# A change to a kernel

A Trainium2 kernel in raw Bass. Each change is traced through the code before it is run; then its result is given, and at the end why.

## The inputs

From the reference program:

~~~python
kernel_name = 'mk_xattn_ffn_d1_seqx_r4_8cfda9'
~~~

The reference program's inputs, by name, type and shape:

~~~text
x: float32 [32, 112, 256]
ctx_1024: float32 [32, 375, 256]
mask_1x1xSxS2_fk1: float32 [1, 1, 112, 375]
L0_xattn_wq_w: float32 [256, 256]
L0_xattn_wq_b: float32 [256]
L0_xattn_wk_w: float32 [256, 256]
L0_xattn_wk_b: float32 [256]
L0_xattn_wv_w: float32 [256, 256]
L0_xattn_wv_b: float32 [256]
L0_xattn_wo_w: float32 [256, 256]
L0_xattn_wo_b: float32 [256]
L0_ffn_rms_w: float32 [256]
L0_ffn_gate_w: float32 [8, 256]
L0_ffn_W1: float32 [8, 256, 1024]
L0_ffn_b1: float32 [8, 1024]
L0_ffn_W2: float32 [8, 1024, 256]
L0_ffn_b2: float32 [8, 256]
~~~

## The kernel

This version passes the check below. Parts that the changes do not touch are left out, as marked.

~~~python
from contextlib import ExitStack
import concourse.bass as bass
from concourse import mybir
ALU = mybir.AluOpType
ACT = mybir.ActivationFunctionType
F32 = mybir.dt.float32
F16 = mybir.dt.float16
BF16 = mybir.dt.bfloat16
I32 = mybir.dt.int32
U32 = mybir.dt.uint32
AX_X = mybir.AxisListType.X
AX_XY = mybir.AxisListType.XY
P = 128
B, T, D = 32, 112, 256
S, CHUNKS = 375, 3
KEYS = CHUNKS * P
ROWS = tuple(min(P, S - c * P) for c in range(CHUNKS))
H = 16
DH = D // H
DT = D // P
HPT = H // DT
VW = DH + 1
QUAD = 4
QUADS = H // QUAD
UNITS = QUADS * CHUNKS
QROWS = T // QUADS
PROB_BUFFERS = 6
NEG_BIG = -1e9
EXPERTS, F = 8, 1024
FT = F // P
FFN_TILES = (B * T + EXPERTS * (P - 1)) // P
DIRECT = B // 2
GROUPS = ((0, 0), (0, 1), (1, 0), (1, 1))
PAIRS = P // (2 * DH)
SCALE_K, SCALE_Q, SCALE_V = 64.0, 64.0, 64.0
SCALE_SCORES = SCALE_K * SCALE_Q
SCALE_W, SCALE_X = 256.0, 64.0
PASSES = ((0, 0), (0, 1), (1, 0))
NO_TOKEN = 8192
ROUNDER = 1.5 * 2.0 ** 23
DOUBLES, SINGLES = 13, FFN_TILES - 2 * 13
UNITS_FFN = DOUBLES + SINGLES
XS_BUFFERS, OUT_BUFFERS, H_BANKS = 8, 4, 4
BANK = 512
ARENA_B = 18960
W_CHUNK = EXPERTS * DT * F // B
LN_EPS, RMS_EPS = 1e-5, 1e-6
PEELED_FIRST, UNROLL = 4, 2
def unit_tiles(u):
    return (2 * u, 2 * u + 1) if u < DOUBLES else (u + DOUBLES,)
def unit_chunks(u):
    return range(4 * u, 4 * u + 4) if u < DOUBLES else range(2 * (u + DOUBLES), 2 * (u + DOUBLES) + 2)
def tiles_through(u):
    return unit_tiles(u)[-1] + 1
def chunks_through(u):
    return unit_chunks(u)[-1] + 1
class Step:
    def __init__(self, base, i=0, in_loop=False):
        self.base, self.i, self.in_loop = base, i, in_loop
    def batch(self, lag):
        return self.i * UNROLL + (self.base - lag) if self.in_loop else self.base - lag
    def exists(self, lag):
        return self.in_loop or 0 <= self.base - lag < B
    def parity(self, lag):
        return (self.base - lag) % 2
    def half(self, lag):
        return self.i + (self.base - lag) // 2 if self.in_loop else (self.base - lag) // 2
def run_steps(eng, body, first=PEELED_FIRST, turn=None):
    last = first + (B - 2 - first) // UNROLL * UNROLL
    for s in range(-1, first):
        body(Step(s))
    for start, stop in ((first, last),) if turn is None else ((first, turn), (turn, last)):
        with eng.Fori(0, (stop - start) // UNROLL) as i:
            for k in range(UNROLL):
                body(Step(start + k, i, True))
    for s in range(last, B + 3):
        body(Step(s))
def wait_count(eng, sem, value):
    if not isinstance(value, int) or value > 0:
        eng.wait_ge(sem, value)
def wait_apart(eng, sem, value, passed):
    if not isinstance(value, int) or value > 0:
        eng.wait_ge(sem, value)
        eng.sem_inc(passed, 1)
def build(nc, x, ctx, mask, wq, bq, wk, bk, wv, bv, wo, bo, rms_w, gate_w, w1, b1, w2, b2, out):
    rows = nc.dram_tensor("rows", [T, B, 2 * D], F32).ap()
    score_rows = nc.dram_tensor("score_rows", [T, B], F32).ap()
    w2_spill = nc.dram_tensor("w2_spill", [P, B - DIRECT, 2, W_CHUNK], F16).ap()
    q_spill = [nc.dram_tensor(f"q_spill{i}", [2, P, DT * 2 * T], F16).ap() for i in range(2)]
    k_spill = [nc.dram_tensor(f"k_spill{i}", [2, P, DT * KEYS], F16).ap() for i in range(2)]
    with ExitStack() as stack:
        def sb(name, shape, dt=F32):
            return stack.enter_context(nc.sbuf_tensor(name, shape, dt))
        def sem(name):
            return stack.enter_context(nc.semaphore(name))
# ... lines 96 to 99 left out
        def carve(which, parts, *shape):
            n = 1
            for d in shape:
                n *= d
            n += n % 2
            if which == "a" and used["a"] + n > arena_a.shape[1]:
                which = "b"
            at = used[which]
            used[which] += n
            arena = arena_a if which == "a" else arena_b
            assert used[which] <= arena.shape[1], (which, used)
            n = 1
            for d in shape:
                n *= d
            flat = arena[0:parts, at:at + n]
            if len(shape) == 1:
                return flat
            names = "abcd"[:len(shape)]
            return flat.rearrange(f"p ({' '.join(names)}) -> p {' '.join(names)}",
                                  **{k: v for k, v in zip(names, shape)})
        ident = sb("ident", [P, P])
# ... lines 121 to 124 left out
        earlier = sb("earlier", [P, 2, EXPERTS * (B + 1)], BF16)
# ... lines 126 to 146 left out
        mask_bias = carve("a", T, S)
        mask_keys = carve("a", P, QUADS * CHUNKS * P // 2).bitcast(BF16).rearrange("p (g c k) -> p g c k", g=QUADS, c=CHUNKS)
        pair_rows = carve("a", P, 2)
        pair_keep = carve("a", P, 2, T)
# ... lines 151 to 157 left out
        x_in = [carve("a", T, D) for _ in range(2)]
        x_tail = carve("a", T, D)
        x_res = [carve("a", T, D) for _ in range(2)]
        xn = carve("a", T, D)
        xnT = carve("a", P, DT, T)
        q_split = carve("a", P, DT * T).bitcast(F16).rearrange("p (s j t) -> p s j t", s=2, j=DT)
        q_parts = [carve("a", P, 2 * DT * T).bitcast(F16).rearrange("p (s j a t) -> p s j a t", s=2, j=DT, a=2)
                   for _ in range(2)]
        k_parts = [carve("a", P, DT * KEYS).bitcast(F16).rearrange("p (s j k) -> p s j k", s=2, j=DT) for _ in range(2)]
        q_stack_words = [carve("a", P, PAIRS * DT * T) for _ in range(2)]
        q_stack = [words.bitcast(F16).rearrange("p (r j a t) -> p r j a t", r=PAIRS, j=DT, a=2)
                   for words in q_stack_words]
        ctx_in = [carve("b", P, CHUNKS, D) for _ in range(2)]
        ctx_parts = [carve("b", P, DT * KEYS).bitcast(F16).rearrange("p (s j k) -> p s j k", s=2, j=DT)
                     for _ in range(2)]
        k_stack_words = [carve("a", P, PAIRS * DT * KEYS // 2) for _ in range(2)]
        k_stack = [words.bitcast(F16).rearrange("p (r j k) -> p r j k", r=PAIRS, j=DT) for words in k_stack_words]
        wv_in = q_stack_words[0][:, 0:DT * D].rearrange("p (t d) -> p t d", t=DT)
        wq_in, wk_in = [words[:, 0:DT * D].rearrange("p (t d) -> p t d", t=DT) for words in k_stack_words]
        b1_rows = k_stack_words[0][0:EXPERTS * FT, DT * D:DT * D + P]
        gw_rows = k_stack_words[1][0:EXPERTS, DT * D:DT * D + D]
        keep_diagonal = q_stack_words[1][0:T, 0:T]
        keep_ones = q_stack_words[1][0:T, T:T + P]
        v_aug = [carve("b", P, CHUNKS, H, VW) for _ in range(2)]
        mask_rows = q_stack_words[1][:, 2 * P:2 * P + KEYS]
        probsT = [carve("b" if i < 2 else "a", P, QUAD * T) for i in range(PROB_BUFFERS)]
        masked_scores = [carve("ab"[i], T, (S + 1) // 2).bitcast(BF16)[:, 0:S] for i in range(2)]
        maxima = carve("a", T, P)
# ... lines 186 to 247 left out
            "p (b n) -> p b n", b=B)[:, :, 0:FFN_TILES]
        in_tile_of = carve("b", T, B * FFN_TILES).bitcast(BF16).rearrange("p (b s n) -> p b s n", b=B, s=2)
        at_place = carve("b", T, B * P // 2).bitcast(BF16).rearrange("p (b q) -> p b q", b=B)
        found_b = carve("b", P, FFN_TILES)
        gather_f = carve("b", P, FFN_TILES)
        scatter_f = carve("b", P, FFN_TILES)
        empty_f = carve("b", P, FFN_TILES)
        unit_cmp = carve("b", 1, UNITS_FFN, EXPERTS)
        unit_sum = carve("b", 1, UNITS_FFN)
        ps = stack.enter_context(nc.psum_tensor("ps", [P, 8, 512], F32))
        scoreT_bank = [ps[:, c, :] for c in range(CHUNKS)]
        shared_bank = [ps[:, CHUNKS + r, :] for r in range(QUAD)]
        proj_bank, ctx_bank = shared_bank[0:2], shared_bank[1:3]
        tail_bank, route_bank, max_bank = shared_bank[2], shared_bank[3], scoreT_bank[CHUNKS - 1]
        out_bank = ps[:, 7, :]
        rank_bank, count_bank, token_bank = ps[:, 0, :], ps[:, 1, :], ps[:, 2, :]
        constants = sem("constants")
        const_dve = sem("const_dve")
        mask_ready = sem("mask_ready")
        weights_loaded = sem("weights_loaded")
        setup_pe = sem("setup_pe")
        setup_copied = sem("setup_copied")
        ctx_loaded = [sem("ctx_loaded0"), sem("ctx_loaded1")]
        x_loaded = [sem("x_loaded0"), sem("x_loaded1")]
        x_tail_loaded = sem("x_tail_loaded")
        mask_cleared = sem("mask_cleared")
        mask_loaded = sem("mask_loaded")
        ln1_stats = sem("ln1_stats")
        ln1_mean = sem("ln1_mean")
        ln1_var = sem("ln1_var")
        rstd_ready = sem("rstd_ready")
        xn_ready = sem("xn_ready")
        res_ready = sem("res_ready")
        ctxT_ready = sem("ctxT_ready")
        ctx_high_ready = sem("ctx_high_ready")
        ctx_low_ready = sem("ctx_low_ready")
        keys_ready = sem("keys_ready")
        k_high_ready = sem("k_high_ready")
        k_low_ready = sem("k_low_ready")
        values_ready = sem("values_ready")
        values_copied = sem("values_copied")
        xnT_ready = sem("xnT_ready")
        xnT_copied = sem("xnT_copied")
        queries_ready = sem("queries_ready")
        q_high_ready = sem("q_high_ready")
        q_low_ready = sem("q_low_ready")
        q_parts_ready = sem("q_parts_ready")
        weights_high_ready = sem("weights_high_ready")
# ... lines 296 to 353 left out
        score_loaded = [sem(f"score_loaded{i}") for i in range(XS_BUFFERS)]
        out_ready = sem("out_ready")
        out_stored = [sem(f"out_stored{i}") for i in range(OUT_BUFFERS)]
        dve_passed = sem("dve_passed")
        sp_passed = sem("sp_passed")
        pool_passed = sem("pool_passed")
        block = stack.enter_context(nc.Block())
        N_WEIGHTS = 12
        Q_MOVED, K_MOVED = 16 * len(GROUPS), 16 * len(GROUPS)
        N_CONST_POOL = 2
        N_CONST_DVE = 27
        N_SETUP_COPIED = 6
        CTX_LOADED = 16 * 2
        @block.sync
        def _(sp):
            def load_batch(b, parity):
                sp.dma_start(ctx_in[parity][:, 0:CHUNKS - 1], ctx[bass.ds(b, 1), 0:(CHUNKS - 1) * P].rearrange(
                    "o (c k) d -> k (o c) d", c=CHUNKS - 1)).then_inc(ctx_loaded[parity], 16)
                sp.dma_start(ctx_in[parity][0:ROWS[-1], CHUNKS - 1], ctx[bass.ds(b, 1), (CHUNKS - 1) * P:S].rearrange(
                    "o k d -> k (o d)")).then_inc(ctx_loaded[parity], 16)
                sp.dma_start(x_in[parity], x[bass.ds(b, 1)].rearrange(
                    "o t d -> t (o d)")).then_inc(x_loaded[parity], 16)
            sp.sem_inc(w2_spilled, 16)
            load_batch(0, 0)
            for dst, src in ((wk_in, wk), (wv_in, wv), (wq_in, wq), (wo_sb, wo)):
                sp.dma_start(dst, src.rearrange("(t p) n -> p t n", p=P)).then_inc(weights_loaded, 16)
            sp.dma_start(bv_cols, bv.rearrange("(t p) -> p t", p=P),
                         allow_slow_non_contiguous=True).then_inc(weights_loaded, 16)
            sp.dma_start(mask_bias, mask.rearrange("a b t s -> (a b t) s")).then_inc(weights_loaded, 16)
            sp.dma_start(bvo, bo.partition_broadcast(T)).then_inc(weights_loaded, 16)
            sp.dma_start(rms_cols, rms_w.rearrange("(t p) -> p t", p=P),
                         allow_slow_non_contiguous=True).then_inc(weights_loaded, 16)
# ... lines 386 to 392 left out
            def step(st):
                if st.exists(0):
                    b, par = st.batch(0), st.parity(0)
                    wait_apart(sp, scoresT_ready, UNITS * (b - 1) if st.in_loop or b > 1 else 0, sp_passed)
                    wait_apart(sp, k_spilled, 16 * (b + 1), sp_passed)
                    for g, (part, _) in enumerate(GROUPS):
                        sp.dma_start(k_stack[par][32 * g:32 * g + 32].rearrange("p r j k -> p r (j k)"),
                                     k_spill[par][part].rearrange("(r i) n -> i r n", r=PAIRS)
                                     ).then_inc(k_stacked[par], 16)
                    wait_apart(sp, q_spilled, 16 * (b + 1), sp_passed)
                    for g, (_, part) in enumerate(GROUPS):
                        sp.dma_start(q_stack[par][32 * g:32 * g + 32].rearrange("p r j a t -> p r (j a t)"),
                                     q_spill[par][part].rearrange("(r i) n -> i r n", r=PAIRS)
                                     ).then_inc(q_stacked[par], 16)
                if st.exists(0) and st.exists(-2):
                    wait_apart(sp, ctxT_ready, DT * (st.batch(0) + 1), sp_passed)
                    wait_apart(sp, xn_ready, st.batch(0) + 1, sp_passed)
                    load_batch(st.batch(-2), st.parity(-2))
                if st.exists(1):
                    b = st.batch(1)
                    wait_apart(sp, res_ready, b, sp_passed)
                    sp.dma_start(x_tail, x[bass.ds(b, 1)].rearrange("o t d -> t (o d)")).then_inc(x_tail_loaded, 16)
                    if st.base - 1 >= DIRECT:
                        wait_apart(sp, w2_split_ready, b + 1, sp_passed)
                        sp.dma_start(w2_spill[:, bass.ds(b - DIRECT, 1), :, :].rearrange("p o s n -> p s (o n)"),
                                     w2_split).then_inc(w2_spilled, 16)
                if st.exists(-1):
                    b, par = st.batch(-1), st.parity(-1)
                    wait_apart(sp, w2_split_ready, b - 1 if st.in_loop or b > 1 else 0, sp_passed)
                    cols = slice(par * W_CHUNK, (par + 1) * W_CHUNK)
                    sp.dma_start(w_in[0][par], w1.rearrange("e (t p) f -> (e t) p f", p=P)[
                        bass.ds(st.half(-1), 1), :, cols].rearrange("o p f -> p (o f)")).then_inc(w_staged[par], 16)
                    sp.dma_start(w_in[1][par].rearrange("p (f d) -> p f d", d=D),
                                 w2.rearrange("e (f p) d -> (e f) p d", p=P)[
                        bass.ds(b * (W_CHUNK // D), W_CHUNK // D)].rearrange("f p d -> p f d")
                                 ).then_inc(w_staged[par], 16)
                    wait_apart(sp, k_stacked[par], K_MOVED * st.half(-1), sp_passed)
                    wait_apart(sp, k_low_ready, DT * (b + 1), sp_passed)
                    sp.dma_start(k_spill[par].rearrange("s p n -> p s n"),
                                 k_parts[par].rearrange("p s j k -> p s (j k)")).then_inc(k_spilled, 16)
                    wait_apart(sp, q_stacked[par], Q_MOVED * st.half(-1), sp_passed)
                    wait_apart(sp, q_parts_ready, 2 * (b + 1), sp_passed)
                    sp.dma_start(q_spill[par].rearrange("s p n -> p s n"),
                                 q_parts[par].rearrange("p s j a t -> p s (j a t)")).then_inc(q_spilled, 16)
                if st.exists(3):
                    wait_apart(sp, centred_ready, st.batch(3) + 1, sp_passed)
                    sp.dma_start(rows[:, bass.ds(st.batch(3), 1), :].rearrange("t o d -> t (o d)"),
                                 row_tile[st.parity(3)]).then_inc(rows_spilled[st.parity(3)], 16)
# ... lines 441 to 460 left out
        def _(pool):
            pool.memset(ident[:, :], 0.0).then_inc(constants, 1)
            pool.wait_ge(constants, 1)
            pool.affine_select(out=ident[:, :], in_=ident[:, :], compare_op=ALU.not_equal, fill=1.0,
# ... lines 465 to 467 left out
            def queries_rstd(b):
                wait_count(pool, xn_ready, b)
                pool.wait_ge(ln1_mean, b + 1)
                pool.tensor_tensor(var1, mv1[:, 1:2], eps_ln, ALU.add).then_inc(ln1_var, 1)
                pool.wait_ge(ln1_var, b + 1)
                pool.tensor_tensor(rstd, var1, minus_half, ALU.pow).then_inc(rstd_ready, 1)
            def split_w1(st):
# ... lines 475 to 477 left out
                scale = w1_scale[:, bass.ds(st.half(0), 1)].to_broadcast([P, W_CHUNK])
                pool.wait_ge(w_staged[par], 32 * (st.half(0) + 1))
                wait_apart(pool, w2_split_ready, b, pool_passed)
                pool.tensor_tensor(w_scaled, w_in[0][par], scale, ALU.mult).then_inc(w1_scaled, 1)
# ... lines 482 to 497 left out
            def mask_queries(st):
                b, par = st.batch(-1), st.parity(-1)
                wait_count(pool, q_spilled, 16 * (b - 1) if st.in_loop or b > 1 else 0)
                wait_count(pool, scores_ready, QUADS * (b - 1) if st.in_loop or b > 1 else 0)
                rows = pair_keep.unsqueeze(1).to_broadcast([P, DT, 2, T])
                for part in range(2):
                    pool.wait_ge(q_low_ready if part else q_high_ready, DT * (b + 1))
                    pool.tensor_tensor(q_parts[par][:, part], q_split[:, part].unsqueeze(2).to_broadcast([P, DT, 2, T]),
                                       rows, ALU.mult).then_inc(q_parts_ready, 1)
            def residual(st):
                b, par = st.batch(1), st.parity(1)
                pool.wait_ge(x_tail_loaded, 16 * (b + 1))
                wait_count(pool, x1_ready, b - 1 if st.in_loop or b > 1 else 0)
                pool.tensor_tensor(x_res[par], x_tail, bvo, ALU.add).then_inc(res_ready, 1)
            def routed_factor(st):
                b = st.batch(2)
                wait_count(pool, centred_ready, b)
                pool.wait_ge(ln2_mean, b + 1)
                pool.tensor_tensor(var2, mv2[:, 1:2], eps_two, ALU.add).then_inc(ln2_var, 1)
                pool.wait_ge(ln2_var, b + 1)
                pool.tensor_tensor(ln2, var2, minus_half, ALU.pow).then_inc(ln2_rstd, 1)
            def route_constants():
                done = [0]
                def then(instruction):
                    done[0] += 1
                    instruction.then_inc(route_const, 1)
                    pool.wait_ge(route_const, done[0])
                def numbers(dst, pattern, base=0, per_partition=0):
                    parts, n = dst.shape[0], 1
                    for d in dst.shape[1:]:
                        n *= d
                    stage = w_scaled[0:parts, 0:n].bitcast(I32)
                    if len(dst.shape) == 3:
                        stage = stage.rearrange("p (a b) -> p a b", a=dst.shape[1])
                    then(pool.iota(stage, pattern=pattern, base=base, channel_multiplier=per_partition))
                    then(pool.tensor_copy(dst, stage))
# ... lines 534 to 589 left out
            def token(t, which):
                return bass.IndirectOffsetOnAxis(ap=tokens[:, t, which:which + 1], axis=0)
# ... lines 592 to 602 left out
            def scatter(t):
                pool.wait_ge(out_ready, t + 1)
                pool.indirect_dma_start(out=out.rearrange("b t d -> (b t) d"), out_offset=token(t, 1),
                                        in_=out_rows[t % OUT_BUFFERS], in_offset=None, bounds_check=B * T - 1,
                                        oob_is_err=False).then_inc(out_stored[t % OUT_BUFFERS], 16)
# ... lines 608 to 613 left out
        def _(act):
# ... lines 615 to 619 left out
            for t in range(DT):
                nc.scalar.activation(gw_sb[:, t], tail_bank[:, t * EXPERTS:(t + 1) * EXPERTS], ACT.Copy,
                                     scale=rms_cols[:, t:t + 1]).then_inc(setup_copied, 1)
            nc.scalar.activation(b1_sb[:, :, :].rearrange("p e f -> p (e f)"),
                                 tail_bank[:, DT * EXPERTS:DT * EXPERTS + EXPERTS * FT], ACT.Copy
                                 ).then_inc(setup_copied, 1)
            def exponentials(st, quad, chunks):
                b = st.batch(1)
                wait_count(act, pv_done, QUADS * b + quad - 1)
                for c in chunks:
                    n, u = ROWS[c], CHUNKS * quad + c
                    act.wait_ge(scoresT_ready, UNITS * b + u + 1)
                    nc.scalar.activation(probsT[u % PROB_BUFFERS][0:n], scoreT_bank[c][0:n, 0:QUAD * T], ACT.Exp,
                                         scale=1.0 / SCALE_SCORES).then_inc(probs_ready, 1)
            def context_high(b, par, j):
                act.wait_ge(ctxT_ready, DT * b + j + 1)
                wait_count(act, values_ready, 2 * (b - 1) if not isinstance(b, int) or b > 1 else 0)
                nc.scalar.activation(ctx_parts[par][:, 0, j, 0:S], ctx_bank[j][:, 0:S], ACT.Copy
                                     ).then_inc(ctx_high_ready, 1)
            def keys_high(b, par, j):
                act.wait_ge(keys_ready, DT * b + j + 1)
                wait_count(act, k_spilled, 16 * (b - 1) if not isinstance(b, int) or b > 1 else 0)
                wait_count(act, scores_ready, QUADS * (b - 1) if not isinstance(b, int) or b > 1 else 0)
                nc.scalar.activation(k_parts[par][:, 0, j, 0:S], proj_bank[j][:, 0:S], ACT.Identity,
                                     bias=bk_sb[:, j:j + 1]).then_inc(k_high_ready, 1)
            def queries_high(b):
                act.wait_ge(queries_ready, b + 1)
                wait_count(act, q_parts_ready, 2 * b)
                for j in range(DT):
                    nc.scalar.activation(q_split[:, 0, j], proj_bank[0][:, j * T:(j + 1) * T], ACT.Identity,
                                         bias=bq_sb[:, j:j + 1]).then_inc(q_high_ready, 1)
            def copy_values(b, par, i):
                act.wait_ge(values_ready, 2 * b + i + 1)
                wait_count(act, pv_done, QUADS * (b - 1) if not isinstance(b, int) or b > 1 else 0)
                n, rows = (2, P) if i == 0 else (1, ROWS[-1])
                nc.scalar.activation(v_aug[par][0:rows, 2 * i:2 * i + n, :, 0:DH],
                                     proj_bank[1 - i][0:rows, 0:n * D].rearrange("p (c h d) -> p c h d", c=n, h=H),
                                     ACT.Copy, scale=1.0 / SCALE_V).then_inc(values_copied, 1)
            def copy_heads(st):
                b = st.batch(2)
                act.wait_ge(pv_done, QUADS * (b + 1))
                wait_count(act, heads_ready, b)
                nc.scalar.activation(oT, out_bank[:, 0:4 * T].rearrange("p (g t) -> p g t", g=4),
                                     ACT.Copy).then_inc(out_copied, 1)
            def copy_queries_in(b):
                act.wait_ge(xnT_ready, b + 1)
                wait_count(act, queries_ready, b)
                nc.scalar.activation(xnT, proj_bank[0][:, 0:DT * T].rearrange("p (j t) -> p j t", j=DT),
                                     ACT.Copy).then_inc(xnT_copied, 1)
            def copy_attention(st):
                b = st.batch(2)
                act.wait_ge(attT_ready, b + 1)
                wait_count(act, wo_ready, b)
                nc.scalar.activation(attT, tail_bank[:, 0:DT * T].rearrange("p (j t) -> p j t", j=DT),
                                     ACT.Copy).then_inc(attT_copied, 1)
            def copy_routed(st):
                b = st.batch(3)
                act.wait_ge(xrT_ready, b + 1)
                wait_count(act, gate_ready, b)
                nc.scalar.activation(xrT, route_bank[:, 0:DT * T].rearrange("p (j t) -> p j t", j=DT),
                                     ACT.Copy).then_inc(xrT_copied, 1)
            def copy_gate(st):
                b = st.batch(3)
                act.wait_ge(gate_ready, b + 1)
                nc.scalar.activation(gate_logits[:, bass.ds(b, 1), :].rearrange("p o e -> p (o e)"),
                                     route_bank[0:T, 0:EXPERTS], ACT.Copy).then_inc(gate_copied, 1)
            def step(st):
                if st.exists(2):
# ... lines 688 to 704 left out
                if st.exists(1):
                    exponentials(st, 2, (0, 1, 2))
                if st.exists(-1):
                    queries_high(st.batch(-1))
                if st.exists(3):
                    copy_routed(st)
                if st.exists(1):
                    exponentials(st, 3, (0, 1, 2))
                if st.exists(0):
                    copy_values(st.batch(0), st.parity(0), 1)
                if st.exists(-2):
                    for j in range(DT):
                        context_high(st.batch(-2), st.parity(-2), j)
                if st.exists(3):
                    copy_gate(st)
            for j in range(DT):
                context_high(0, 0, j)
            run_steps(act, step)
            act.wait_ge(logits_centred, 1)
            nc.scalar.activation(gate_exp, gate_exp, ACT.Exp).then_inc(gate_exp_ready, 1)
            def rows_high(u):
                n = P * len(unit_tiles(u))
                act.wait_ge(xsT_ready, u + 1)
                if u >= 2:
                    act.wait_ge(h_ready, chunks_through(u - 2))
                nc.scalar.activation(x_parts[u % 2][:, 0, :, 0:n], ps[:, 0, 0:DT * n].rearrange("p (j t) -> p j t", j=DT),
                                     ACT.Copy, scale=SCALE_X).then_inc(x_high_ready, 1)
            def activate(u):
                n = P * len(unit_tiles(u))
                e = act.value_load(unit_expert[0:1, u:u + 1], min_val=0, max_val=EXPERTS - 1)
                for q, g in enumerate(unit_chunks(u)):
# ... lines 736 to 738 left out
                    for i in range(BANK // n):
                        last = nc.scalar.activation(
                            h_act[g % H_BANKS][:, i * n:(i + 1) * n], ps[:, 1 + g % H_BANKS, i * n:(i + 1) * n], ACT.Silu,
                            bias=b1_sb[:, bass.ds(e, 1), q * (BANK // n) + i], scale=1.0 / (SCALE_W * SCALE_X))
                    last.then_inc(h_activated, 1)
            act.wait_ge(route, N_ROUTE)
# ... lines 745 to 750 left out
        def _(pe):
            pe.wait_ge(constants, N_CONST_POOL)
            pe.wait_ge(weights_loaded, 16 * N_WEIGHTS)
            for j in range(DT):
                mm = pe.transpose(tail_bank[:, j * EXPERTS:(j + 1) * EXPERTS], gw_rows[:, j * P:(j + 1) * P],
                                  ident[0:EXPERTS, 0:EXPERTS])
            mm = pe.transpose(tail_bank[:, DT * EXPERTS:DT * EXPERTS + EXPERTS * FT], b1_rows,
                              ident[0:EXPERTS * FT, 0:EXPERTS * FT])
            mm.then_inc(setup_pe, 1)
            pe.wait_ge(const_dve, N_CONST_DVE)
            for j in range(DT):
                mm = pe.matmul(proj_bank[0][0:T, 0:D], bv_rep[:, j, :], wo_sb[:, j, :], start=j == 0, stop=j == DT - 1)
            mm.then_inc(setup_pe, 1)
            pe.matmul(proj_bank[1][:, 0:T], keep_ones, keep_diagonal, start=True, stop=True).then_inc(setup_pe, 1)
            pe.wait_ge(setup_copied, N_SETUP_COPIED)
            def bank_free(st, quad, r):
                if st.exists(0):
                    pe.wait_ge(max_ready, H * st.batch(0) + QUAD * quad + r + 1)
            def scores(st, quad):
                b, par = st.batch(0), st.parity(0)
                j, a = quad // 2, quad % 2
                if quad == 0:
                    pe.wait_ge(q_parts_ready, 2 * b + 1)
                    pe.wait_ge(k_low_ready, DT * (b + 1))
                    wait_count(pe, values_copied, 2 * b)
                    if st.exists(-1):
                        pe.wait_ge(ctx_low_ready, DT * (b + 2))
                    if st.exists(4):
                        wait_count(pe, gate_copied, st.batch(3))
                elif quad == 1:
                    if st.exists(-1):
                        pe.wait_ge(k_low_ready, DT * (b + 2))
                    if st.exists(2):
                        pe.wait_ge(att_ready, st.batch(2) + 1)
                elif quad == 2:
                    if st.exists(-1):
                        pe.wait_ge(xnT_copied, b + 2)
                    pe.wait_ge(values_copied, 2 * b + 1)
                    if st.exists(2):
                        pe.wait_ge(attT_copied, st.batch(2) + 1)
                else:
                    if st.exists(-1):
                        pe.wait_ge(q_low_ready, DT * (b + 2))
                    if st.exists(2):
                        pe.wait_ge(x1_ready, st.batch(2) + 1)
# ... lines 796 to 803 left out
            def transpose_maxima(st):
                pe.wait_ge(max_ready, H * (st.batch(0) + 1))
                if st.exists(1):
                    pe.wait_ge(probs_ready, UNITS * (st.batch(1) + 1))
                pe.transpose(max_bank[:, 0:T], maxima, ident[0:T, 0:T]).then_inc(maxT_ready, 1)
            def scores_transposed(st, quad, chunks):
                b, par = st.batch(1), st.parity(1)
                if quad == 0 and 0 in chunks:
                    pe.wait_ge(max_rows_ready, b + 1)
                    pe.wait_ge(q_stacked[par], Q_MOVED * (st.half(1) + 1))
                    pe.wait_ge(k_stacked[par], K_MOVED * (st.half(1) + 1))
                for c in chunks:
                    u = CHUNKS * quad + c
                    wait_count(pe, probs_ready, UNITS * b + u - (CHUNKS - 1))
                    bank = scoreT_bank[c]
                    pe.matmul(bank[:, 0:QUAD * T], mask_keys[:, quad, c, :],
                              max_rows[par].rearrange("p h t -> p (h t)"), start=True, stop=False)
                    for i in range(2):
                        j, r = quad // 2, (2 * quad + i) % PAIRS
                        mm = pe.matmul(bank[:, 2 * i * T:2 * (i + 1) * T], k_stack[par][:, r, j, c * P:(c + 1) * P],
                                       q_stack[par][:, r, j].rearrange("p a t -> p (a t)"), start=False, stop=i == 1)
                    mm.then_inc(scoresT_ready, 1)
            def values(st, lag, quad):
                b, par = st.batch(lag), st.parity(lag)
                if quad == 0:
                    pe.wait_ge(values_copied, 2 * (b + 1))
                    wait_count(pe, out_copied, b)
                for c in range(CHUNKS):
                    n, u = ROWS[c], CHUNKS * quad + c
                    pe.wait_ge(probs_ready, UNITS * b + u + 1)
                    for r in range(QUAD):
                        mm = pe.matmul(out_bank[32 * r:32 * r + VW, quad * T:(quad + 1) * T],
                                       v_aug[par][0:n, c, QUAD * quad + r, :],
                                       probsT[u % PROB_BUFFERS][0:n, r * T:(r + 1) * T],
                                       start=c == 0, stop=c == CHUNKS - 1)
                mm.then_inc(pv_done, 1)
            def transpose_context(b, par, half, j):
                pe.wait_ge(ctx_loaded[par], CTX_LOADED * (half + 1))
                if j == 0:
                    wait_count(pe, k_low_ready, DT * b)
                for c in range(CHUNKS):
                    n = ROWS[c]
                    mm = pe.transpose(ctx_bank[j][:, c * P:c * P + n], ctx_in[par][0:n, c, j * P:(j + 1) * P],
                                      ident[0:n, 0:n])
                mm.then_inc(ctxT_ready, 1)
            def project_keys(st, j):
                b, par = st.batch(-1), st.parity(-1)
                bank_free(st, 0, j)
                if j == 0:
                    pe.wait_ge(ctx_low_ready, DT * (b + 1))
                for k in range(DT):
                    for n, (w_part, c_part) in enumerate(PASSES):
                        mm = pe.matmul(proj_bank[j][:, 0:S], wk_parts[:, w_part, k, j * P:(j + 1) * P],
                                       ctx_parts[par][:, c_part, k, 0:S], start=k == 0 and n == 0,
                                       stop=k == DT - 1 and n == len(PASSES) - 1)
                mm.then_inc(keys_ready, 1)
            def project_values(st, c):
                b, par = st.batch(0), st.parity(0)
                if c == 0:
                    bank_free(st, 1, 1)
                elif c == CHUNKS - 1:
                    bank_free(st, 3, 0)
                bank = proj_bank[1] if c < CHUNKS - 1 else proj_bank[0]
                for k in range(DT):
                    for n, (w_part, c_part) in enumerate(PASSES):
                        mm = pe.matmul(bank[:, (c % 2) * D:(c % 2 + 1) * D],
                                       ctx_parts[par][:, c_part, k, c * P:(c + 1) * P], wv_parts[:, w_part, k, :],
                                       start=k == 0 and n == 0, stop=k == DT - 1 and n == len(PASSES) - 1)
                if c > 0:
                    mm.then_inc(values_ready, 1)
            def transpose_queries(st):
                b = st.batch(-1)
                bank_free(st, 1, 0)
                pe.wait_ge(k_low_ready, DT * b + 1)
                pe.wait_ge(xn_ready, b + 1)
                for j in range(DT):
                    mm = pe.transpose(proj_bank[0][:, j * T:(j + 1) * T], xn[:, j * P:(j + 1) * P], ident[0:T, 0:T])
                mm.then_inc(xnT_ready, 1)
            def project_queries(st):
                b = st.batch(-1)
                bank_free(st, 2, 0)
                pe.wait_ge(xnT_copied, b + 1)
                for j in range(DT):
                    for k in range(DT):
                        mm = pe.matmul(proj_bank[0][:, j * T:(j + 1) * T], wq_sb[:, k, j * P:(j + 1) * P],
                                       xnT[:, k, :], start=k == 0, stop=k == DT - 1)
                mm.then_inc(queries_ready, 1)
            def transpose_heads(st):
                b = st.batch(2)
                bank_free(st, 0, 2)
                wait_count(pe, x1_ready, b)
                pe.wait_ge(out_copied, b + 1)
                for g in range(4):
                    mm = pe.transpose(tail_bank[0:T, g * P:(g + 1) * P], oT[:, g, :], ident[:, :])
                mm.then_inc(heads_ready, 1)
            def transpose_attention(st):
                bank_free(st, 1, 2)
                pe.wait_ge(att_ready, st.batch(2) + 1)
                for j in range(DT):
                    mm = pe.transpose(tail_bank[:, j * T:(j + 1) * T], att[:, j * P:(j + 1) * P], ident[0:T, 0:T])
                mm.then_inc(attT_ready, 1)
            def project_attention(st):
                bank_free(st, 2, 2)
                pe.wait_ge(attT_copied, st.batch(2) + 1)
                for j in range(DT):
                    mm = pe.matmul(tail_bank[0:T, 0:D], attT[:, j, :], wo_sb[:, j, :],
                                   start=j == 0, stop=j == DT - 1)
                mm.then_inc(wo_ready, 1)
            def transpose_routed(st):
                b = st.batch(3)
                bank_free(st, 2, 3)
                wait_count(pe, gate_copied, b)
                pe.wait_ge(centred_ready, b + 1)
                for j in range(DT):
                    mm = pe.transpose(route_bank[:, j * T:(j + 1) * T], row_tile[st.parity(3)][:, j * P:(j + 1) * P],
                                      ident[0:T, 0:T])
                mm.then_inc(xrT_ready, 1)
            def gate(st):
                b = st.batch(3)
                bank_free(st, 3, 3)
                pe.wait_ge(xrT_copied, b + 1)
                for j in range(DT):
                    mm = pe.matmul(route_bank[0:T, 0:EXPERTS], xrT[:, j, :], gw_sb[:, j, :],
                                   start=j == 0, stop=j == DT - 1)
                mm.then_inc(gate_ready, 1)
            def step(st):
# ... lines 930 to 971 left out
                if st.exists(3):
                    transpose_routed(st)
                if st.exists(1):
                    scores_transposed(st, 3, (0,))
                if st.exists(1):
                    values(st, 1, 2)
                if st.exists(0):
                    scores(st, 3)
                if st.exists(1):
                    scores_transposed(st, 3, (1, 2))
                if st.exists(0):
                    project_values(st, 2)
                if st.exists(-2):
                    for j in range(DT):
                        bank_free(st, 3, 1 + j)
                        transpose_context(st.batch(-2), st.parity(-2), st.half(-2), j)
                if st.exists(3):
                    gate(st)
                if st.exists(0):
                    transpose_maxima(st)
            for j in range(DT):
                transpose_context(0, 0, 0, j)
            run_steps(pe, step)
            pe.wait_ge(route_const, N_ROUTE_CONST)
            pe.wait_ge(route, R_ONEHOT)
            for c in range(2):
                mm = pe.matmul(count_bank[:, c * T:(c + 1) * T],
                               onehot[:, EXPERTS // 2 * c:EXPERTS // 2 * (c + 1), :].rearrange("p e b -> p (e b)"),
                               ones[:, :], start=True, stop=True)
            mm.then_inc(counts_ready, 1)
            pe.wait_ge(route, R_COUNTS)
            for c in range(2):
                pe.matmul(rank_bank[0:T, 0:EXPERTS * (B + 1)], batch_counts[:, c, :], earlier[:, c, :],
                          start=c == 0, stop=False)
# ... lines 1006 to 1074 left out
        def _(dve):
# ... lines 1076 to 1086 left out
            for par in range(2):
                dve.memset(ctx_parts[par][:, :, :, S:KEYS].rearrange("p s j k -> p (s j) k"), 0.0).then_inc(const_dve, 1)
                dve.memset(k_parts[par][:, :, :, S:KEYS].rearrange("p s j k -> p (s j) k"), 0.0).then_inc(const_dve, 1)
            dve.wait_ge(weights_loaded, 16 * N_WEIGHTS)
# ... lines 1091 to 1112 left out
            dve.wait_ge(mask_ready, 2)
            nc.vector.tensor_scalar(keep_diagonal, ident[0:T, 0:T], row_keep, None, ALU.mult).then_inc(const_dve, 1)
            nc.vector.tensor_scalar(mask_bias, mask_bias, NEG_BIG, SCALE_SCORES, ALU.mult, ALU.mult
                                    ).then_inc(mask_ready, 1)
# ... lines 1117 to 1122 left out
            for g in range(QUADS):
                first = slice(32 * g, 32 * g + QUAD)
                dve.memset(mask_keys[first, g].rearrange("p c k -> p (c k)"), 1.0).then_inc(mask_ready, 1)
                nc.vector.tensor_copy(head_rows[first], ident[first, 32 * g:32 * g + QUAD]).then_inc(mask_ready, 1)
                nc.vector.tensor_copy(maxima[:, 32 * g + QUAD:32 * (g + 1)], ident[0:T, QROWS * g:QROWS * (g + 1)]
                                      ).then_inc(const_dve, 1)
            dve.wait_ge(setup_pe, 3)
            nc.vector.tensor_tensor(bvo, proj_bank[0][0:T, 0:D], bvo, ALU.add).then_inc(setup_copied, 1)
            for a in range(2):
                nc.vector.tensor_scalar(pair_keep[:, a], proj_bank[1][:, 0:T], pair_rows[:, a:a + 1], None, ALU.mult
                                        ).then_inc(setup_copied, 1)
            dve.wait_ge(mask_ready, 3 + 3 * QUADS)
            def context_low(b, par, j):
                dve.wait_ge(ctx_high_ready, DT * b + j + 1)
                nc.vector.tensor_tensor(ctx_parts[par][:, 1, j, 0:S], ctx_bank[j][:, 0:S], ctx_parts[par][:, 0, j, 0:S],
                                        ALU.subtract).then_inc(ctx_low_ready, 1)
            def keys_low(b, par, j):
                dve.wait_ge(k_high_ready, DT * b + j + 1)
                nc.vector.scalar_tensor_tensor(
                    out=k_parts[par][:, 1, j, 0:S], in0=proj_bank[j][:, 0:S], scalar=bk_sb[:, j:j + 1],
                    in1=k_parts[par][:, 0, j, 0:S], op0=ALU.add, op1=ALU.subtract).then_inc(k_low_ready, 1)
            def queries_low(b):
                dve.wait_ge(q_high_ready, DT * (b + 1))
                for j in range(DT):
                    nc.vector.scalar_tensor_tensor(
                        out=q_split[:, 1, j], in0=proj_bank[0][:, j * T:(j + 1) * T], scalar=bq_sb[:, j:j + 1],
                        in1=q_split[:, 0, j], op0=ALU.add, op1=ALU.subtract).then_inc(q_low_ready, 1)
            def queries_stats(b, parity, half):
                dve.wait_ge(x_loaded[parity], 16 * (half + 1))
                nc.vector.bn_stats(st1, x_in[parity]).then_inc(ln1_stats, 1)
                wait_apart(dve, ln1_stats, b + 1, dve_passed)
                nc.vector.bn_aggr(mv1, st1).then_inc(ln1_mean, 1)
# ... lines 1155 to 1170 left out
            def spread_maxima(st):
                b, par = st.batch(0), st.parity(0)
                wait_count(dve, scoresT_ready, UNITS * (b - 1) if st.in_loop or b > 1 else 0)
                dve.wait_ge(maxT_ready, b + 1)
                nc.vector.tensor_tensor(max_rows[par], max_bank[:, 0:T].unsqueeze(1).to_broadcast([P, QUAD, T]),
                                        head_rows.unsqueeze(2).to_broadcast([P, QUAD, T]), ALU.mult
                                        ).then_inc(max_rows_ready, 1)
            def normalize_queries(b, par):
                wait_count(dve, xnT_ready, b)
                dve.wait_ge(rstd_ready, b + 1)
                nc.vector.tensor_scalar(xn, x_in[par], mv1[:, 0:1], rstd[:, 0:1], ALU.subtract,
                                        ALU.mult).then_inc(xn_ready, 1)
            def centre(st):
                b, par = st.batch(3), st.parity(3)
                dve.wait_ge(ln2_rstd, b + 1)
                nc.vector.tensor_scalar(row_tile[par][:, 0:D], row_tile[par][:, D:], mv2[:, 0:1], ln2, ALU.subtract,
                                        ALU.mult).then_inc(centred_ready, 1)
            def divide_heads(st):
                b = st.batch(2)
                heads = tail_bank[0:T, :].rearrange("p (h w) -> p h w", w=32)
                dve.wait_ge(heads_ready, b + 1)
                nc.vector.reciprocal(rden, heads[:, :, DH]).then_inc(rden_ready, 1)
                dve.wait_ge(rden_ready, b + 1)
                nc.vector.tensor_tensor(att.rearrange("p (h d) -> p h d", h=H), heads[:, :, 0:DH],
                                        rden.unsqueeze(2).to_broadcast([T, H, DH]), ALU.mult
                                        ).then_inc(att_ready, 1)
            def add_residual(st):
                b, par = st.batch(2), st.parity(2)
                dve.wait_ge(wo_ready, b + 1)
                dve.wait_ge(res_ready, b + 1)
                wait_count(dve, rows_spilled[par], 16 * st.half(2))
                nc.vector.tensor_tensor(row_tile[par][:, D:], tail_bank[0:T, 0:D], x_res[par], ALU.add).then_inc(x1_ready, 1)
                dve.wait_ge(x1_ready, b + 1)
                nc.vector.bn_stats(st2, row_tile[par][:, D:]).then_inc(ln2_stats, 1)
                wait_apart(dve, ln2_stats, b + 1, dve_passed)
                nc.vector.bn_aggr(mv2, st2).then_inc(ln2_mean, 1)
# ... lines 1207 to 1242 left out
            def link(instruction):
                done[0] += 1
                instruction.then_inc(route, 1)
                dve.wait_ge(route, done[0])
            def over_experts(ap):
                return ap.unsqueeze(1).to_broadcast([T, EXPERTS, B])
# ... lines 1249 to 1328 left out
            def rows_low(u):
                n = P * len(unit_tiles(u))
                dve.wait_ge(x_high_ready, u + 1)
                nc.vector.scalar_tensor_tensor(
                    out=x_parts[u % 2][:, 1, :, 0:n], in0=ps[:, 0, 0:DT * n].rearrange("p (j t) -> p j t", j=DT),
                    scalar=SCALE_X, in1=x_parts[u % 2][:, 0, :, 0:n], op0=ALU.mult, op1=ALU.subtract
                    ).then_inc(x_low_ready, 1)
# ... lines 1336 to 1367 left out
R_MAX, R_ONEHOT, R_COUNTS, R_TILES, R_TOKENS, N_ROUTE = 1, 5, 6, 37, 43, 48
N_ROUTE_CONST = 38
_INS = ["x", "ctx_1024", "mask_1x1xSxS2_fk1", "L0_xattn_wq_w", "L0_xattn_wq_b", "L0_xattn_wk_w", "L0_xattn_wk_b",
        "L0_xattn_wv_w", "L0_xattn_wv_b", "L0_xattn_wo_w", "L0_xattn_wo_b", "L0_ffn_rms_w", "L0_ffn_gate_w",
        "L0_ffn_W1", "L0_ffn_b1", "L0_ffn_W2", "L0_ffn_b2"]
def kernel(**inputs):
    import numpy as np
    import concourse.bacc as bacc
    from concourse.bass_utils import run_bass_kernel_spmd
    nc = bacc.Bacc("TRN2", target_bir_lowering=False, num_devices=1)
    arrays, args = {}, []
    for name in _INS:
        a = np.ascontiguousarray(inputs[name])
        arrays[f"in_{name}"] = a
        args.append(nc.dram_tensor(f"in_{name}", a.shape, mybir.dt.from_np(a.dtype), kind="ExternalInput").ap())
    out = nc.dram_tensor("out", (B, T, D), F32, kind="ExternalOutput").ap()
    build(nc, *args, out)
    r = run_bass_kernel_spmd(nc, [arrays], core_ids=[0])
    return r.results[0]["out"]
~~~

## The check

Each version is built for the chip and then run in the instruction-level simulator with its race detector on. The run must end, and the outputs must be finite and agree with the reference within bounds. A version can fail by a data race, a semaphore race, a deadlock, NaN or inf, wrong values, a read of memory that it has not written, or a refusal by the build. The simulator fills memory that was never written with NaN and refuses most reads of bytes that still belong to an earlier tile.

## Change 1, to the kernel above

~~~diff
--- before.py
+++ after.py
@@ -167,7 +167,7 @@
         q_stack_words = [carve("a", P, PAIRS * DT * T) for _ in range(2)]
         q_stack = [words.bitcast(F16).rearrange("p (r j a t) -> p r j a t", r=PAIRS, j=DT, a=2)
                    for words in q_stack_words]
-        ctx_in = [carve("b", P, CHUNKS, D) for _ in range(2)]
+        ctx_in = [carve("b", P, DT, S) for _ in range(2)]
         ctx_parts = [carve("b", P, DT * KEYS).bitcast(F16).rearrange("p (s j k) -> p s j k", s=2, j=DT)
                      for _ in range(2)]
         k_stack_words = [carve("a", P, PAIRS * DT * KEYS // 2) for _ in range(2)]
@@ -257,7 +257,7 @@
         ps = stack.enter_context(nc.psum_tensor("ps", [P, 8, 512], F32))
         scoreT_bank = [ps[:, c, :] for c in range(CHUNKS)]
         shared_bank = [ps[:, CHUNKS + r, :] for r in range(QUAD)]
-        proj_bank, ctx_bank = shared_bank[0:2], shared_bank[1:3]
+        proj_bank = shared_bank[0:2]
         tail_bank, route_bank, max_bank = shared_bank[2], shared_bank[3], scoreT_bank[CHUNKS - 1]
         out_bank = ps[:, 7, :]
         rank_bank, count_bank, token_bank = ps[:, 0, :], ps[:, 1, :], ps[:, 2, :]
@@ -278,7 +278,6 @@
         rstd_ready = sem("rstd_ready")
         xn_ready = sem("xn_ready")
         res_ready = sem("res_ready")
-        ctxT_ready = sem("ctxT_ready")
         ctx_high_ready = sem("ctx_high_ready")
         ctx_low_ready = sem("ctx_low_ready")
         keys_ready = sem("keys_ready")
@@ -363,14 +362,11 @@
         N_CONST_POOL = 2
         N_CONST_DVE = 27
         N_SETUP_COPIED = 6
-        CTX_LOADED = 16 * 2
         @block.sync
         def _(sp):
             def load_batch(b, parity):
-                sp.dma_start(ctx_in[parity][:, 0:CHUNKS - 1], ctx[bass.ds(b, 1), 0:(CHUNKS - 1) * P].rearrange(
-                    "o (c k) d -> k (o c) d", c=CHUNKS - 1)).then_inc(ctx_loaded[parity], 16)
-                sp.dma_start(ctx_in[parity][0:ROWS[-1], CHUNKS - 1], ctx[bass.ds(b, 1), (CHUNKS - 1) * P:S].rearrange(
-                    "o k d -> k (o d)")).then_inc(ctx_loaded[parity], 16)
+                sp.dma_start(ctx_in[parity], ctx[bass.ds(b, 1)].rearrange("o (j p) s -> p (o j) s", p=P)
+                             ).then_inc(ctx_loaded[parity], 16)
                 sp.dma_start(x_in[parity], x[bass.ds(b, 1)].rearrange(
                     "o t d -> t (o d)")).then_inc(x_loaded[parity], 16)
             sp.sem_inc(w2_spilled, 16)
@@ -405,7 +401,7 @@
                                      q_spill[par][part].rearrange("(r i) n -> i r n", r=PAIRS)
                                      ).then_inc(q_stacked[par], 16)
                 if st.exists(0) and st.exists(-2):
-                    wait_apart(sp, ctxT_ready, DT * (st.batch(0) + 1), sp_passed)
+                    wait_apart(sp, ctx_low_ready, DT * (st.batch(0) + 1), sp_passed)
                     wait_apart(sp, xn_ready, st.batch(0) + 1, sp_passed)
                     load_batch(st.batch(-2), st.parity(-2))
                 if st.exists(1):
@@ -631,10 +627,10 @@
                     act.wait_ge(scoresT_ready, UNITS * b + u + 1)
                     nc.scalar.activation(probsT[u % PROB_BUFFERS][0:n], scoreT_bank[c][0:n, 0:QUAD * T], ACT.Exp,
                                          scale=1.0 / SCALE_SCORES).then_inc(probs_ready, 1)
-            def context_high(b, par, j):
-                act.wait_ge(ctxT_ready, DT * b + j + 1)
+            def context_high(b, par, half, j):
+                act.wait_ge(ctx_loaded[par], 16 * (half + 1))
                 wait_count(act, values_ready, 2 * (b - 1) if not isinstance(b, int) or b > 1 else 0)
-                nc.scalar.activation(ctx_parts[par][:, 0, j, 0:S], ctx_bank[j][:, 0:S], ACT.Copy
+                nc.scalar.activation(ctx_parts[par][:, 0, j, 0:S], ctx_in[par][:, j], ACT.Copy
                                      ).then_inc(ctx_high_ready, 1)
             def keys_high(b, par, j):
                 act.wait_ge(keys_ready, DT * b + j + 1)
@@ -714,11 +710,11 @@
                     copy_values(st.batch(0), st.parity(0), 1)
                 if st.exists(-2):
                     for j in range(DT):
-                        context_high(st.batch(-2), st.parity(-2), j)
+                        context_high(st.batch(-2), st.parity(-2), st.half(-2), j)
                 if st.exists(3):
                     copy_gate(st)
             for j in range(DT):
-                context_high(0, 0, j)
+                context_high(0, 0, 0, j)
             run_steps(act, step)
             act.wait_ge(logits_centred, 1)
             nc.scalar.activation(gate_exp, gate_exp, ACT.Exp).then_inc(gate_exp_ready, 1)
@@ -771,10 +767,9 @@
                 j, a = quad // 2, quad % 2
                 if quad == 0:
                     pe.wait_ge(q_parts_ready, 2 * b + 1)
+                    pe.wait_ge(q_low_ready, DT * (b + 1))
                     pe.wait_ge(k_low_ready, DT * (b + 1))
                     wait_count(pe, values_copied, 2 * b)
-                    if st.exists(-1):
-                        pe.wait_ge(ctx_low_ready, DT * (b + 2))
                     if st.exists(4):
                         wait_count(pe, gate_copied, st.batch(3))
                 elif quad == 1:
@@ -837,15 +832,6 @@
                                        probsT[u % PROB_BUFFERS][0:n, r * T:(r + 1) * T],
                                        start=c == 0, stop=c == CHUNKS - 1)
                 mm.then_inc(pv_done, 1)
-            def transpose_context(b, par, half, j):
-                pe.wait_ge(ctx_loaded[par], CTX_LOADED * (half + 1))
-                if j == 0:
-                    wait_count(pe, k_low_ready, DT * b)
-                for c in range(CHUNKS):
-                    n = ROWS[c]
-                    mm = pe.transpose(ctx_bank[j][:, c * P:c * P + n], ctx_in[par][0:n, c, j * P:(j + 1) * P],
-                                      ident[0:n, 0:n])
-                mm.then_inc(ctxT_ready, 1)
             def project_keys(st, j):
                 b, par = st.batch(-1), st.parity(-1)
                 bank_free(st, 0, j)
@@ -981,16 +967,10 @@
                     scores_transposed(st, 3, (1, 2))
                 if st.exists(0):
                     project_values(st, 2)
-                if st.exists(-2):
-                    for j in range(DT):
-                        bank_free(st, 3, 1 + j)
-                        transpose_context(st.batch(-2), st.parity(-2), st.half(-2), j)
                 if st.exists(3):
                     gate(st)
                 if st.exists(0):
                     transpose_maxima(st)
-            for j in range(DT):
-                transpose_context(0, 0, 0, j)
             run_steps(pe, step)
             pe.wait_ge(route_const, N_ROUTE_CONST)
             pe.wait_ge(route, R_ONEHOT)
@@ -1134,7 +1114,7 @@
             dve.wait_ge(mask_ready, 3 + 3 * QUADS)
             def context_low(b, par, j):
                 dve.wait_ge(ctx_high_ready, DT * b + j + 1)
-                nc.vector.tensor_tensor(ctx_parts[par][:, 1, j, 0:S], ctx_bank[j][:, 0:S], ctx_parts[par][:, 0, j, 0:S],
+                nc.vector.tensor_tensor(ctx_parts[par][:, 1, j, 0:S], ctx_in[par][:, j], ctx_parts[par][:, 0, j, 0:S],
                                         ALU.subtract).then_inc(ctx_low_ready, 1)
             def keys_low(b, par, j):
                 dve.wait_ge(k_high_ready, DT * b + j + 1)
@@ -1377,7 +1357,7 @@
     nc = bacc.Bacc("TRN2", target_bir_lowering=False, num_devices=1)
     arrays, args = {}, []
     for name in _INS:
-        a = np.ascontiguousarray(inputs[name])
+        a = np.ascontiguousarray(inputs[name].transpose(0, 2, 1) if name == "ctx_1024" else inputs[name])
         arrays[f"in_{name}"] = a
         args.append(nc.dram_tensor(f"in_{name}", a.shape, mybir.dt.from_np(a.dtype), kind="ExternalInput").ap())
     out = nc.dram_tensor("out", (B, T, D), F32, kind="ExternalOutput").ap()
~~~

### Trace

1. Hunks in order.
- `ctx_in` goes from `[P, CHUNKS, D]` (768 words) to `[P, DT, S]` (750 words), two buffers in arena b.
- `ctx_bank` (shared banks 1 and 2), semaphore `ctxT_ready` and `CTX_LOADED` go.
- `load_batch`: two context DMAs become one, so `ctx_loaded[parity]` gains 16 per batch instead of 32.
- SP's reload guard becomes `ctx_low_ready >= DT * (b + 1)`.
- `context_high` gains `half`, waits on `ctx_loaded` and reads `ctx_in`; both its call sites follow.
- `scores`, quad 0: gains a `q_low_ready` wait, loses the `ctx_low_ready` wait.
- `transpose_context` and its two call sites are removed.
- `context_low` reads `ctx_in` in place of the bank.
- The host transposes `ctx_1024`.

2. Shapes. The old source `ctx[b, 0:256]` with `d` of 256 shows the array as (32, 375, 256); transposed it is (32, 256, 375). `"o (j p) s -> p (o j) s"` with p=128 gives [128, 2, 375], equal to the destination. Element (p, j, s) is context row s, feature 128j+p. The old transpose put `ctx_in[0:n, c, j*P:(j+1)*P]` transposed at columns `c*P`, which is also feature 128j+p at partition p, key c*128+k. Meaning is preserved. All 375 columns of both j are written before a read, on all partitions. `ctx_1024` is the second entry of `_INS` and its array's shape is passed to `dram_tensor`, so the declared tensor follows.

3. Operands. ACT Copy reads fp32 SBUF [128, 375] and writes fp16 SBUF. DVE subtract takes two SBUF tensors, both starting at partition 0. The Trainium skill's VectorE page describes a hang for two SBUF inputs starting in different quadrants; here the quadrants agree. The sharing of the second read port with GpSimd is an exclusive lock, a matter of time and not of values.

4. Space. Arena b loses 2*18 = 36 words here, and 750 is even, so `n % 2` adds nothing. The next b carves, such as `ctx_parts` and `v_aug`, move down by 36 words and 4-byte alignment holds. How the routing and FFN carves overlay the arena is in left-out lines and is not guessed at.

5. Does the count reach the wait? Batch 0: `context_high(0, 0, 0, 0)` waits `ctx_loaded[0] >= 16`, one DMA. Step -1: batch 1, parity 1, half (−1+2)//2 = 0, wait 16. Its load is in left-out lines, but the old PE wait needed the same load under the same half. Step 0: batch 2, parity 0, half 1, wait 32. Loop step base 4: batch 2i+6, half i+3, wait 16*(i+4); at i=0 batch 6 is the fourth load of parity 0, 64. Step 29: batch 31, half 15, 256, the sixteenth load. Every count matches.

6. Can two DMAs on one `ctx_loaded` be in flight together? The Trainium skill's DMA page warns that a partial sum from a second DMA can satisfy a wait. Batch 2's load is issued after `ctx_low_ready >= 2`, which follows batch 0's `context_low`, which follows `ctx_high_ready`, which follows ACT's wait for 16. So the first DMA is complete before the second is issued, and the same chain repeats each two batches.

7. Overwrite of `ctx_in`. Its readers are now ACT `context_high` and DVE `context_low`, no longer PE. SP at step b waits for both low halves of batch b, then loads b+2 into the same parity. Each low half waits `ctx_high_ready, DT * b + j + 1`, so ACT's reads are ordered through it. `x_in` keeps its `xn_ready` guard.

8. Overwrite of `ctx_parts`. `context_high` at batch b keeps `values_ready >= 2*(b-1)`: project_values through batch b-2 is finished, and PE issued project_keys of b-2 before. The TensorE page says matmuls complete in program order. `context_low` follows by `ctx_high_ready`. At the start ACT no longer waits for PE setup before batch 0, but the DVE memsets touch only columns S:KEYS, disjoint from 0:S.

9. What did the removed PE waits protect? `k_low_ready, DT * b` and `bank_free(3, 1 + j)` guarded banks 1 and 2 for the transposes themselves. Do later writers lean on them?
- Bank 1 after keys of batch b+1: the next writer is `scores` quad 1, which waits `k_low_ready, DT * (b + 2)`; after step -1, quad 0 of step 0 waits `k_low_ready >= 2`. Covered.
- Row maxima of quad 3: `transpose_maxima` waits `max_ready, H * (b + 1)` at the end of every step with scores, before any next-step write of banks 1 and 2.
- Bank 2: `transpose_heads` waits `x1_ready, b`, and `scores` quad 3 waits `x1_ready` of the current tail.

10. What did the removed `ctx_low_ready, DT * (b + 2)` in quad 0 carry? Directly, the read of banks 1 and 2 by `context_low`, which no longer exists. Indirectly, DVE progress past `queries_low`. Step 0 is the sharp case: bank 0 last held batch 0's queries, and no `scores` quad 3 ran in step -1. The added `q_low_ready >= DT * (0 + 1)` = 2 covers it; `queries_low(b)` gives two increments. In step b>0 the previous quad 3 already waited for the same value. Bank 1 and bank 0 value copies are covered by `values_copied, 2 * b`; bank 3 by `gate_copied`.

11. Does `project_keys` still have its data? `j == 0` waits `ctx_low_ready, DT * (b + 1)`. This DVE increment also follows DVE's setup in program order, and ACT's `context_high(0)` follows ACT's setup, as before, so the split weights remain behind it.

12. Could a cycle form? SP step b waits for `ctx_low_ready` of batch b, produced by ACT and DVE at the end of step b-2 from a load issued by SP at step b-2. `context_high(b+2)` needs SP step b, whose waits are on keys and queries of batch b (step b-1) and `scoresT_ready` 12*(b-1), reached in PE step b-1. Nothing waits forward. `gate` moves up in PE order, yet it waits `xrT_copied`, and ACT does `copy_routed` before `context_high`.

13. Did SP lose PE progress with `ctxT_ready`? Overwriting `k_stack` and `q_stack` is guarded by `scoresT_ready`, the spills by `k_stacked` and `q_stacked`. None used `ctxT_ready`.

14. Values. The high part is still fp16 of the context and the low part the fp32 remainder; the source is now read without passing through PE. No loss appears.

15. Weighing: no fault was found. The riskiest new access is DMA overwriting `ctx_in` under ACT and DVE reads, closed by `wait_apart(sp, ctx_low_ready, DT * (st.batch(0) + 1), sp_passed)`; the next is bank 0 in step 0, closed by the new `q_low_ready` wait. The remaining doubt is the overlays and step bodies left out. The forecast is a pass.

Verdict before the run: it passes the check (chance of passing: 88 in 100).

### Result

The version passed the check. It also gave the right result on a Trainium2 chip.

## Why change 1 passed

A near version failed with a data race:

~~~text
PsumBankConflict: PSUM bank conflict (core 0): PE WRITE(ps) and the earlier DVE READ(ps) both use PSUM bank 3, partitions 0-31, and nothing orders them: the earlier instruction is DVE instruction #61 and engine PE is only synchronized with DVE instructions through #58.
[cut]
~~~

From that version to this one:

~~~diff
--- before.py
+++ after.py
@@ -768,4 +768,5 @@
                 if quad == 0:
                     pe.wait_ge(q_parts_ready, 2 * b + 1)
+                    pe.wait_ge(q_low_ready, DT * (b + 1))
                     pe.wait_ge(k_low_ready, DT * (b + 1))
                     wait_count(pe, values_copied, 2 * b)
~~~

The easiest place to break it was `scores` quad 0 in step 0. Bank 3 is `shared_bank[0]`, which is also `proj_bank[0]` (`CHUNKS` is 3). In step -1 it held batch 0's queries, which DVE reads in `queries_low`.

The remaining older waits do not cover that read. `q_parts_ready >= 2 * 0 + 1` needs only Pool's part 0, which waits `q_high_ready`; `k_low_ready >= 2` covers DVE's work only through `keys_low`. Before the change, `ctx_low_ready >= DT * (0 + 2)` = 4 brought PE past batch 1's `context_low`, and with it past earlier DVE work; that DVE places `queries_low` earlier is likely, since its step body is left out. The change drops this wait.

`pe.wait_ge(q_low_ready, DT * (b + 1))` now names the read itself: 2 at batch 0. The near version lacks exactly this line, and its message reports a PE write to bank 3 against DVE read #61, with PE synchronized only through #58. The read is likely one of the two in `queries_low`; the message names no function.

The deciding rule, that two engines on one bank and quadrant must be ordered, comes from the message and from the Trainium skill's PSUM page. Later steps already had the wait: quad 3 of the previous step requires `q_low_ready >= DT * (b + 1)`.

The trace in hindsight. Step 10 decided it: it named bank 0 of the shared four, batch 0's queries, step 0 as the sharp case and the added wait of 2, which is the near version's conflict on PSUM bank 3. Step 8 overstates one point: ACT's setup reads the results of PE's setup transposes in `tail_bank` before `context_high(0, 0, 0, 0)`, so ACT still follows that part of PE's setup; its conclusion on the disjoint columns stands. Step 10's phrase "DVE progress past `queries_low`" rested on DVE's step order, which is left out; step 8 on ACT's setup waits, step 11 on where the split weights are made, and step 4 on the arena overlays. The result settles the overlay and step-body doubts of step 15 for this check, and the chip run was right too.

To carry over. When a change removes a semaphore wait because its own data path is gone, list the other reads on the signalling engine that the wait ordered by program order, above all in the first trip, where no previous step's wait stands in for it.
